# A change to a kernel

A Trainium2 kernel in raw Bass. Each change is traced through the code before it is run; then its result is given, and at the end why.

## The inputs

From the reference program:

~~~python
kernel_name = 'mk_seq_postln_d1_jaxref_r8_5696b8'
~~~

The reference program's inputs, by name, type and shape:

~~~text
L0_attn_x: float32 [8, 512, 128]
L0_attn_Wq: float32 [128, 128]
L0_attn_Wk: float32 [128, 128]
L0_attn_Wv: float32 [128, 128]
L0_attn_Wo: float32 [128, 128]
L0_ffn_gate_weight: float32 [8, 128]
L0_ffn_W1: float32 [8, 128, 512]
L0_ffn_b1: float32 [8, 512]
L0_ffn_W2: float32 [8, 512, 128]
L0_ffn_b2: float32 [8, 128]
L0_ffn_Ws1: float32 [128, 512]
L0_ffn_bs1: float32 [512]
L0_ffn_Ws2: float32 [512, 128]
L0_ffn_bs2: float32 [128]
~~~

## The kernel

This version passes the check below. Parts that the changes do not touch are left out, as marked.

~~~python
from contextlib import ExitStack
import concourse.bass as bass
from concourse import mybir
ALU = mybir.AluOpType
ACT = mybir.ActivationFunctionType
AX = mybir.AxisListType
F32 = mybir.dt.float32
F32R = mybir.dt.float32r
BF16 = mybir.dt.bfloat16
U32 = mybir.dt.uint32
I32 = mybir.dt.int32
DEBUG = False
P = 128
NB = 8
S = 512
D = 128
NH = 16
DK = 8
NG = 4
NC = S // P
NE = 8
NX = NE + 1
F = 512
NF = F // P
TOK = NB * S
NCH = TOK // P
TOPK = 2 * TOK
EPS = 1e-5
SCALE = DK ** -0.5
NEG = -1e30
# ... lines 31 to 49 stand in the diff
    v, h, y = work[:, 0, :], work[:, 1, :], work[:, 2, :]
    nc.vector.tensor_scalar(v, var, EPS, None, ALU.add)
    dve.drain()
    nc.vector.tensor_scalar(h.bitcast(U32), v.bitcast(U32), 1, None, ALU.logical_shift_right)
    dve.drain()
    nc.vector.tensor_scalar(y.bitcast(I32), h.bitcast(I32), -1.0, float(0x5F3759DF), ALU.mult, ALU.add)
    dve.drain()
    for _ in range(3):
        nc.vector.tensor_tensor(h, y, y, ALU.mult)
        dve.drain()
        nc.vector.tensor_tensor(h, h, v, ALU.mult)
        dve.drain()
        nc.vector.tensor_scalar(h, h, -0.5, 1.5, ALU.mult, ALU.add)
        dve.drain()
# ... lines 64 to 100 stand in the diff
            return ctx.enter_context(nc.sbuf_tensor(name, shape, dt))
        def sem(name):
            return ctx.enter_context(nc.semaphore(name))
        idb = sb("idb", [P, P], BF16)
        maskb = sb("maskb", [P, P], BF16)
# ... lines 106 to 127 stand in the diff
        xn = sb("xn", [P, NC, D])
        res = sb("res", [P, NC, D])
        bst = sb("bst", [P, NC, 6])
        bag = sb("bag", [P, NC, 2])
        nw = sb("nw", [P, 4, NC])
        x1T = sb("x1T", [P, S])
        lg = sb("lg", [P, NC, NE])
# ... lines 135 to 156 stand in the diff
        pv_done = sem("pv_done")
        o_out = sem("o_out")
        v_done, v_out = sem("v_done"), sem("v_out")
        ot_done, ot_out = sem("ot_done"), sem("ot_out")
        at_done, at_out = sem("at_done"), sem("at_out")
        wo_done, r_done, n_done = sem("wo_done"), sem("r_done"), sem("n_done")
# ... lines 163 to 229 stand in the diff
                sp.wait_ge(lg_fin, 8)
                sp.dma_start(out.rearrange("(c p) d -> p c d", p=P), x1[:]).then_inc(xr_in, 16)
                sp.dma_start(dbg, score[:]).then_inc(xr_in, 16)
                sp.wait_ge(xr_in, 160)
        @block.gpsimd
# ... lines 235 to 254 stand in the diff
                s, k = at
                g, u = divmod(s, 4)
                if has(t, 0) and u == 0 and k == 0 and g > 0:
                    mask(t, g - 1)
                if has(t, 0) and at == (15, 1):
                    mask(t, NG - 1)
                if has(t, 2) and at in SUM_AT:
# ... lines 262 to 280 stand in the diff
                for i in range(NC):
                    blk = pexp[:, g % 2, :, SEG[i]:SEG[i] + P]
                    nc.gpsimd.affine_select(out=blk, in_=blk, compare_op=ALU.is_ge, fill=0.0, base=0,
                                            pattern=[[0, 4], [1, P]], channel_multiplier=-1).then_inc(p_masked, 1)
            def body(t):
                for s in range(16):
                    for k in range(2):
                        place(t, (s, k))
            bodies(nc.gpsimd, body)
        @block.scalar
        def _(act):
            def exponentials(t, s, k):
                g, u = divmod(s, 4)
                act.wait_ge(b_done, 48 * t + 3 * s + k + 1)
                if k == 0 and u == 0 and (g > 1 or later(t, 0)):
                    act.wait_ge(pv_done, 4 * t + g - 1)
                blocks = BSTEPS[k]
                first, width = SEG[blocks[0]], sum(S - P * i for i in blocks)
# ... lines 299 to 317 stand in the diff
                    act.wait_ge(at_done, t)
                    nc.scalar.activation(attnT[:], ps[:, MISC, :], ACT.Copy).then_inc(at_out, 1)
                if has(t, -1) and at == XT_AT:
                    act.wait_ge(xt_done, t)
                    if later(t, -1):
                        act.wait_ge(x1l_done, t - 1)
                    nc.scalar.activation(x1T[:], ps[:, MISC, :], ACT.Copy).then_inc(xt_out, 1)
                    nc.scalar.activation(x1h[:, bass.ds((t - 1) * S, S)], ps[:, MISC, :], ACT.Copy).then_inc(xt_out, 1)
# ... lines 326 to 339 stand in the diff
                    if u == 0 and g > 1 and has(t, 0):
                        act.wait_ge(pv_done, 4 * t + g - 1)
                        if g == 2 and later(t, 0):
                            act.wait_ge(ot_done, 2 * t)
                        nc.scalar.activation(oT[:, g - 2, :], ps[:, 6, :], ACT.Copy).then_inc(o_out, 1)
                    if u == 0 and g < 2 and has(t, -1):
                        act.wait_ge(pv_done, 4 * t + g - 1)
                        nc.scalar.activation(oT[:, 2 + g, :], ps[:, 6, :], ACT.Copy).then_inc(o_out, 1)
                    for k in range(3):
                        if has(t, 0):
                            exponentials(t, s, k)
                        if k < 2:
                            place(t, (s, k))
# ... lines 353 to 388 stand in the diff
                if i == 0:
                    pe.wait_ge(p_masked, 16 * t + 4 * g + 4)
                    if g > 0 or later(t, 0):
                        pe.wait_ge(o_out, 4 * t + g)
                    if g == 0:
                        pe.wait_ge(v_out, t + 1)
                for j in range(4):
                    last = nc.tensor.matmul(ps[32 * j:32 * j + 32, 6, P * i:S], vaug[:, i, 4 * g + j, :],
                                            pexp[:, g % 2, j, SEG[i]:SEG[i] + S - P * i], start=(i == 0), stop=(i == NC - 1),
# ... lines 398 to 440 stand in the diff
                                                start=True, stop=True)
# ... lines 442 to 483 stand in the diff
                for s in range(16):
                    g, u = divmod(s, 4)
                    for k in range(3):
                        if has(t, 0):
                            exponents(t, s, k)
                        if k < 2:
                            maxima(t, s, k)
                            place(t, (s, k))
                    if g > 0 and has(t, 0):
                        values(t, g - 1, u)
                    if g == 0 and has(t, -1):
                        values(t - 1, NG - 1, u)
# ... lines 496 to 521 stand in the diff
                    dve.wait_ge(ot_done, 2 * (t - 1) + half + 1)
                    if half == 0 and later(t, -1):
                        dve.wait_ge(at_done, t - 1)
                    sums = ps[:, MISC, 0:8 * 36].rearrange("p (c h k) -> p c h k", c=2, k=9)
                    nc.vector.reciprocal(rec[:], sums[:, :, :, 8])
                    dve.drain()
                    nc.vector.tensor_tensor(attn[:, 2 * half:2 * half + 2, :].rearrange("p c (h d) -> p c h d", d=DK),
                                            sums[:, :, :, 0:DK], rec[:].unsqueeze(3).to_broadcast([P, 2, NH, DK]),
                                            ALU.mult).then_inc(ot_out, 1)
                    dve.drain()
                if has(t, -1) and at == WO_AT:
                    dve.wait_ge(wo_done, t)
                    dve.wait_ge(xr_in, 16 * t)
                    nc.vector.tensor_tensor(res[:].rearrange("p c d -> p (c d)"), ps[:, MISC, :],
                                            xres[:].rearrange("p c d -> p (c d)"), ALU.add).then_inc(r_done, 1)
                    dve.drain()
                    for c in range(NC):
                        nc.vector.bn_stats(bst[:, c, :], res[:, c, :])
                    dve.drain()
                    for c in range(NC):
                        nc.vector.bn_aggr(bag[:, c, :], bst[:, c, :])
                    dve.drain()
# ... lines 544 to 547 left out
                    for c in range(NC):
                        last = nc.vector.tensor_scalar(xn[:, c, :], res[:, c, :], bag[:, c, 0:1], y[:, c:c + 1],
                                                       ALU.subtract, ALU.mult)
                    last.then_inc(n_done, 1)
                if has(t, -1) and at == LG_AT:
# ... lines 553 to 555 left out
                    dve.drain()
                    nc.vector.tensor_tensor(lg[:], logits, lsm[:, 0, :].unsqueeze(2).to_broadcast([P, NC, NE]),
                                            ALU.subtract).then_inc(lg_sub, 1)
                    dve.wait_ge(lg_exp, t)
                    nc.vector.tensor_reduce(lsm[:, 1, :], lg[:], AX.X, ALU.add)
                    dve.drain()
                    nc.vector.reciprocal(lsm[:, 0, :], lsm[:, 1, :])
                    dve.drain()
                    dst = score[:, bass.ds((t - 1) * NC, NC), :]
                    nc.vector.tensor_tensor(dst, lg[:], lsm[:, 0, :].unsqueeze(2).to_broadcast([P, NC, NE]),
                                            ALU.mult).then_inc(lg_fin, 1)
# ... lines 567 to 572 stand in the diff
            bodies(nc.vector, body)
def experts(nc, kept):
    (w1, w2, sele_f, id_sb, b1_sb, b2_sb, x1, x1h, x1l, score, out) = (
        kept[k] for k in ("w1", "w2", "sele_f", "id_sb", "b1_sb", "b2_sb", "x1", "x1h", "x1l", "score", "out"))
# ... lines 577 to 580 left out
    with ctx:
        def sb(name, shape, dt=F32):
            return ctx.enter_context(nc.sbuf_tensor(name, shape, dt))
        def sem(name):
            return ctx.enter_context(nc.semaphore(name))
        ones = sb("ones", [P, P])
        before = sb("before", [P, P])
        ones_row = sb("ones_row", [P, NS])
        thr, trial, cand, need = (sb(n, [P, 1]) for n in ("thr", "trial", "cand", "need"))
        count = sb("count", [P, 1])
# ... lines 591 to 594 left out
        gate = sb("gate", [P, NCH, NE])
# ... lines 596 to 601 left out
        acc = sb("acc", [P, TOK])
# ... lines 603 to 606 left out
        part = sb("part", [P, 2, S])
# ... lines 608 to 611 left out
        pe_ps = ctx.enter_context(nc.psum_tensor("pe_ps", [P, 8, 512], F32))
# ... lines 613 to 624 left out
        def after(eng, signal, value):
            if not isinstance(value, int) or value > 0:
                eng.wait_ge(signal, value)
# ... lines 628 to 635 left out
        def _(sp):
# ... lines 637 to 653 left out
        def _(pool):
# ... lines 655 to 658 left out
            nc.gpsimd.affine_select(out=before[:], in_=before[:], compare_op=ALU.is_gt, fill=0.0, base=0,
                                    pattern=[[1, P]], channel_multiplier=-1).then_inc(built, 1)
# ... lines 661 to 670 left out
        def _(act):
# ... lines 672 to 674 left out
            def expert(e, buf):
                for t in range(NT):
                    u = NT * e + t
                    for f in range(NF):
                        act.wait_ge(up_done, NF * u + f + 1)
# ... lines 680 to 682 left out
                    if not isinstance(e, int) or e > 0:
                        act.wait_ge(g_done, u - NT + 1)
                        act.wait_ge(y_done, u - 1)
                        nc.scalar.activation(gbc[:, t % 2, :], pe_ps[:, 6, :], ACT.Copy).then_inc(g_out, 1)
            all_experts(nc.scalar, expert)
        @block.tensor
        def _(pe):
            pe.wait_ge(built, 1)
            for k in range(BITS + 1):
                pe.wait_ge(counted, k + 1)
                nc.tensor.matmul(pe_ps[:, 7, 0:1], ones[:], count[:], start=True, stop=True).then_inc(totalled, 1)
            pe.wait_ge(eq_done, 1)
            nc.tensor.matmul(pe_ps[:, 5, 0:NS], ones[:], equal[:].rearrange("p e c -> p (e c)"), start=True, stop=True)
            nc.tensor.matmul(pe_ps[:, 6, 0:NS], before[:], equal[:].rearrange("p e c -> p (e c)"),
                             start=True, stop=True).then_inc(eq_sums, 1)
# ... lines 698 to 704 stand in the diff
                u = NT * e + t
                after(pe, y_done, u - 1)
                n = 0
                for f in range(NF):
                    w = slice(P * f, P * (f + 1))
                    pe.wait_ge(hl_done, NF * u + f + 1)
                    for a, b in ((w2h, hh), (w2l, hh), (w2h, hl)):
                        last = nc.tensor.matmul(pe_ps[:, 4 + t % 2, :], a[:, buf, w], b[:, t % 2, f, :],
                                                start=(n == 0), stop=(n == 3 * NF - 1))
                        n += 1
                last.then_inc(down_done, 1)
            def final(t):
# ... lines 717 to 723 stand in the diff
                for t in range(NT):
                    u = NT * e + t
                    for f in range(NF):
# ... lines 727 to 729 left out
                        for n, (a, b) in enumerate(((w1h, x1h), (w1l, x1h), (w1h, x1l))):
                            last = nc.tensor.matmul(pe_ps[:, f, :], a[:, buf, w], b[:, xs], start=(n == 0), stop=(n == 2))
                        last.then_inc(up_done, 1)
# ... lines 733 to 749 left out
        def _(dve):
            def split(e, buf):
# ... lines 752 to 758 left out
                for w, hi, lo in ((0, w1h, w1l), (1, w2h, w2l)):
                    last = nc.vector.tensor_tensor(lo[:, buf, :], w_stage[:, w, :], hi[:, buf, :].bitcast(F32), ALU.subtract)
# ... lines 761 to 763 left out
            flat = score[:].rearrange("p c e -> p (c e)")
# ... lines 765 to 810 left out
            def final(t):
                dve.wait_ge(fin_tr, t + 1)
                rows = res2[:, NC * t:NC * (t + 1), :].rearrange("p c d -> p (c d)")
# ... lines 814 to 821 left out
            def expert(e, buf):
                for t in range(NT):
                    u = NT * e + t
                    after(dve, down_done, u - 1)
                    for f in range(NF + 1):
# ... lines 827 to 829 left out
                        if f > 0:
                            dve.wait_ge(hh_done, NF * u + f)
                            nc.vector.tensor_tensor(hl[:, t % 2, f - 1, :], h[:, f - 1, :],
                                                    hh[:, t % 2, f - 1, :].bitcast(F32), ALU.subtract).then_inc(hl_done, 1)
# ... lines 834 to 845 left out
            dve.drain()
            y = rstd(nc, dve, bag2[:, :, 1], nw2)
            for c in range(NCH):
                last = nc.vector.tensor_scalar(res2[:, c, :], res2[:, c, :], bag2[:, c, 0:1], y[:, c:c + 1],
                                               ALU.subtract, ALU.mult)
                if c % NC == NC - 1:
                    last.then_inc(fin_ready, 1)
def rope_tables():
    import numpy as np
    pos = np.arange(S, dtype=np.float32)
# ... lines 856 to 862 stand in the diff
    import numpy as np
    import concourse.bacc as bacc
# ... lines 865 to 871 stand in the diff
    w2 = np.concatenate([f["Ws2"][None], f["W2"]], 0).reshape(NX, NF, P, D).transpose(2, 0, 1, 3).reshape(P, NX * F)
    b1 = np.concatenate([f["bs1"][None], f["b1"]], 0).reshape(NX * NF, P).T
    b2 = np.concatenate([f["bs2"][None], f["b2"]], 0).T
    cos, sin = rope_tables()
    selo = np.zeros((P, 36), np.float32)
    for j in range(4):
        for c in range(9):
            selo[32 * j + c, 9 * j + c] = 1.0
# ... lines 880 to 889 stand in the diff
    aps = {k: nc.dram_tensor(k, v.shape, mybir.dt.from_np(v.dtype), kind="ExternalInput").ap() for k, v in arrays.items()}
    out = nc.dram_tensor("y", (TOK, D), F32, kind="ExternalOutput").ap()
    dbg = nc.dram_tensor("dbg", (P, NCH, NE), F32, kind="ExternalOutput").ap() if DEBUG else None
# ... lines 893 to 895 left out
~~~

## The check

Each version is built for the chip and then run in the instruction-level simulator with its race detector on. The run must end, and the outputs must be finite and agree with the reference within bounds. A version can fail by a data race, a semaphore race, a deadlock, NaN or inf, wrong values, a read of memory that it has not written, or a refusal by the build. The simulator fills memory that was never written with NaN and refuses most reads of bytes that still belong to an earlier tile.

## Change 1, to the kernel above

~~~diff
--- before.py
+++ after.py
@@ -31,19 +31,29 @@
 SEG = {0: 0, 1: 512, 3: 896, 2: 1024}
 SEGW = 1280
 BSTEPS = [(0,), (1, 3), (2,)]
-Q_AT, QS_AT, K_AT, KS_AT, M0_AT, V_AT = (0, 0), (0, 1), (1, 0), (1, 1), (2, 0), (4, 0)
-OT_AT, AT_AT, WO_AT, M1_AT, XT_AT, LG_AT = ((5, 0), (6, 0)), (7, 0), (8, 0), (9, 0), (11, 0), (12, 0)
-PROJ_AT = (Q_AT, QS_AT, K_AT, KS_AT)
-M_AT = (M0_AT, M1_AT)
-SUM_AT, HI_AT, LO_AT = ((1, 0), (2, 0)), ((3, 0), (3, 1)), ((4, 0), (4, 1))
+MROW = 3 * P // 4
+SUM_AT, HI_AT, LO_AT = ((11, 0), (12, 0)), ((1, 1), (2, 0)), ((2, 1), (3, 0))
+MISC_USERS = (
+    ("m1", 0, (1, 0)), ("v", 0, (4, 0)), ("m2", 0, (5, 0)), ("ot0", -1, (5, 1)), ("ot1", -1, (6, 1)), ("at", -1, (7, 1)),
+    ("wo", -1, (8, 1)), ("m3", 0, (9, 0)), ("proj0", 2, (10, 0)), ("proj1", 2, (10, 1)), ("proj2", 2, (11, 0)),
+    ("proj3", 2, (11, 1)), ("xt", -1, (12, 1)), ("m0", 1, (13, 0)), ("lg", -1, (14, 1)))
+MISC_AT = {name: at for name, _, at in MISC_USERS}
+V_AT, AT_AT, WO_AT, XT_AT, LG_AT = (MISC_AT[k] for k in ("v", "at", "wo", "xt", "lg"))
+OT_AT = (MISC_AT["ot0"], MISC_AT["ot1"])
+PROJ_AT = tuple(MISC_AT[f"proj{w}"] for w in range(4))
+M_AT = {MISC_AT[f"m{g}"]: g for g in range(NG)}
+LATE = (("wo", D), ("gw", NE), ("ident", P), ("selo", 36), ("heads", 4), ("minus", 1), ("b1", NX * NF), ("b2", NX))
 def has(t, lag):
     return not isinstance(t, int) or 0 <= t + lag < NB
 def later(t, lag):
     return not isinstance(t, int) or t + lag > 0
+def group_after(t, g, ahead):
+    lag, g = divmod(g + ahead, NG)
+    return (lag, g) if has(t, lag) else None
 def maxima_of(t, s, k):
-    lag, g = (1, 2 + s // 4) if s < 8 else (2, (s - 8) // 4)
-    if not has(t, lag):
+    if (which := group_after(t, s // 4, 2)) is None:
         return None
+    lag, g = which
     jp, i = divmod(2 * (s % 4) + k, NC)
     return lag, g, jp, i, 8 * g + 4 * jp + i
 def rstd(nc, dve, var, work):
@@ -64,37 +74,32 @@
         nc.vector.tensor_tensor(y, y, h, ALU.mult)
         dve.drain()
     return y
-def moe_layer(nc, xT, xr, wqT, wqsT, wkT, wksT, wvT, woT, gwT, w1, w2, b1, b2, cosT, sinT, ident, selo, sele, out, dbg=None):
+def moe_layer(nc, xT, xr, early, late, w1, w2, sele, out, dbg=None):
     ctx = ExitStack()
     with ctx:
         def sb(name, shape, dt=F32):
             return ctx.enter_context(nc.sbuf_tensor(name, shape, dt))
         def sem(name):
             return ctx.enter_context(nc.semaphore(name))
-        wproj = sb("wproj", [P, 5, D])
-        wo_sb = sb("wo_sb", [P, D])
-        gw_sb = sb("gw_sb", [P, NE])
-        cos_sb = sb("cos_sb", [P, S])
-        sin_sb = sb("sin_sb", [P, S])
-        id_sb = sb("id_sb", [P, P])
-        selo_sb = sb("selo_sb", [P, 36])
+        early_sb = sb("early_sb", [P, 5 * D + 2 * S])
+        wproj = early_sb[:, 0:5 * D].rearrange("p (w d) -> p w d", w=5)
+        cos_sb, sin_sb = early_sb[:, 5 * D:5 * D + S], early_sb[:, 5 * D + S:]
+        late_sb = sb("late_sb", [P, sum(w for _, w in LATE)])
+        wo_sb, gw_sb, id_sb, selo_sb, heads, minus, b1_sb, b2_sb = (
+            late_sb[:, sum(w for _, w in LATE[:k]):sum(w for _, w in LATE[:k + 1])] for k in range(len(LATE)))
         sele_f = sb("sele_f", [NE, NE * P])
-        b1_sb = sb("b1_sb", [P, NX * NF])
-        b2_sb = sb("b2_sb", [P, NX])
         x1 = sb("x1", [P, NCH, D])
         x1h = sb("x1h", [P, TOK], F32R)
         x1l = sb("x1l", [P, TOK], F32R)
         score = sb("score", [P, NCH, NE])
-        loaded = sem("loaded")
-        loads = ((wproj[:, 0, :], wqT), (wproj[:, 1, :], wqsT), (wproj[:, 2, :], wkT), (wproj[:, 3, :], wksT),
-                 (wproj[:, 4, :], wvT), (wo_sb[:], woT), (gw_sb[:], gwT), (cos_sb[:], cosT), (sin_sb[:], sinT),
-                 (id_sb[:], ident), (selo_sb[:], selo), (sele_f[:], sele), (b1_sb[:], b1), (b2_sb[:], b2))
+        loaded, loaded_late = sem("loaded"), sem("loaded_late")
         attention(nc, locals())
         experts(nc, locals())
 def attention(nc, kept):
-    (xT, xr, wproj, wo_sb, gw_sb, cos_sb, sin_sb, id_sb, selo_sb, x1, x1h, x1l, score, loaded, loads, out, dbg) = (
-        kept[k] for k in ("xT", "xr", "wproj", "wo_sb", "gw_sb", "cos_sb", "sin_sb", "id_sb", "selo_sb", "x1", "x1h",
-                          "x1l", "score", "loaded", "loads", "out", "dbg"))
+    (xT, xr, early, late, sele, early_sb, late_sb, sele_f, wproj, wo_sb, gw_sb, cos_sb, sin_sb, id_sb, selo_sb, heads, minus,
+     x1, x1h, x1l, score, loaded, loaded_late, out, dbg) = (kept[k] for k in (
+         "xT", "xr", "early", "late", "sele", "early_sb", "late_sb", "sele_f", "wproj", "wo_sb", "gw_sb", "cos_sb", "sin_sb",
+         "id_sb", "selo_sb", "heads", "minus", "x1", "x1h", "x1l", "score", "loaded", "loaded_late", "out", "dbg"))
     ctx = ExitStack()
     with ctx:
         def sb(name, shape, dt=F32):
@@ -106,22 +111,17 @@
         xq = sb("xq", [P, S])
         xv = sb("xv", [P, S])
         xres = sb("xres", [P, NC, D])
-        minus = sb("minus", [P, 1])
         rot = sb("rot", [P, 2, S])
         rsum = sb("rsum", [P, 2, S])
-        den_hi = sb("den_hi", [P, 2, S], F32R)
-        den_lo = sb("den_lo", [P, 2, S], F32R)
-        qa = sb("qa", [P, NG, S], F32R)
-        ka = sb("ka", [P, NG, S], F32R)
-        qb = sb("qb", [P, NG, S], F32R)
-        kb = sb("kb", [P, NG, S], F32R)
+        den = sb("den", [P, 4, S], F32R)
+        qk = sb("qk", [P, NG + 2, S], F32R)
+        km = sb("km", [P, NG, 4, S], F32R)
+        idr = sb("idr", [P, P], F32R)
         vaug = sb("vaug", [P, NC, NH, 32])
         pexp = sb("pexp", [P, 2, 4, SEGW])
         oT = sb("oT", [P, NG, S])
-        rmax = sb("rmax", [P, NC, NH])
-        mT = [sb(f"mT{k}", [NH // 2, S]) for k in range(2)]
-        m_hi = [sb(f"m_hi{k}", [NH // 2, S], F32R) for k in range(2)]
-        m_lo = [sb(f"m_lo{k}", [NH // 2, S], F32R) for k in range(2)]
+        rmax = sb("rmax", [P, 2, NC, 4])
+        rmax2 = sb("rmax2", [P, NC, P], F32R)
         rec = sb("rec", [P, 2, NH])
         attn = sb("attn", [P, NC, D])
         attnT = sb("attnT", [P, S])
@@ -135,22 +135,21 @@
         lsm = sb("lsm", [P, 2, NC])
         ps = ctx.enter_context(nc.psum_tensor("ps", [P, 8, 512], F32))
         MISC = 7
-        ready = sem("ready")
+        ready, stacks_ready = sem("ready"), sem("stacks_ready")
         xq_in, xv_in, xr_in = sem("xq_in"), sem("xv_in"), sem("xr_in")
         proj_done = sem("proj_done")
         rope_mul = sem("rope_mul")
         rope_sum = sem("rope_sum")
         rope_hi = sem("rope_hi")
         rope_lo = sem("rope_lo")
-        fill_a = [sem(f"fill_a{g}") for g in range(NG)]
-        fill_b = [sem(f"fill_b{g}") for g in range(NG)]
-        fill_m = [sem(f"fill_m{g}") for g in range(NG)]
+        fill = [sem(f"fill{g}") for g in range(NG)]
+        zeroed = sem("zeroed")
+        km_dve, km_act = sem("km_dve"), sem("km_act")
+        m_split = sem("m_split")
+        m_tr = sem("m_tr")
+        m_out = sem("m_out")
         a_done = sem("a_done")
         a_max = sem("a_max")
-        mt_done = sem("mt_done")
-        mt_out = sem("mt_out")
-        mhi_done = sem("mhi_done")
-        mlo_done = sem("mlo_done")
         b_done = sem("b_done")
         b_exp = sem("b_exp")
         p_masked = sem("p_masked")
@@ -163,67 +162,56 @@
         xt_done, xt_out, x1_kept = sem("xt_done"), sem("xt_out"), sem("x1_kept")
         x1l_done = sem("x1l_done")
         lg_done, lg_sub, lg_exp, lg_fin = sem("lg_done"), sem("lg_sub"), sem("lg_exp"), sem("lg_fin")
-        k_rows = sem("k_rows")
         sp_step, pool_step = sem("sp_step"), sem("pool_step")
-        READY = 1
         block = ctx.enter_context(nc.Block())
         def bodies(eng, body):
-            body(-2)
-            body(-1)
-            body(0)
-            with eng.Fori(1, NB - 3) as t:
+            for t in range(-2, 2):
                 body(t)
-            body(NB - 3)
-            body(NB - 2)
-            body(NB - 1)
-            body(NB)
+            with eng.Fori(2, NB - 2) as t:
+                body(t)
+            for t in range(NB - 2, NB + 1):
+                body(t)
         @block.sync
         def _(sp):
-            for dst, src in loads:
-                sp.dma_start(dst, src).then_inc(loaded, 16)
+            sp.dma_start(early_sb[:], early).then_inc(loaded, 16)
+            sp.dma_start(xq[:], xT[:, 0:S]).then_inc(xq_in, 16)
+            sp.dma_start(late_sb[:], late).then_inc(loaded_late, 16)
+            sp.dma_start(sele_f[:], sele).then_inc(loaded_late, 16)
             def after(signal, value):
                 sp.wait_ge(signal, value)
                 sp.sem_inc(sp_step, 1)
             def body(t):
                 for g in range(NG):
-                    if has(t, 1):
-                        if has(t, 0):
-                            after(b_done, 48 * t + 12 * g + 12)
-                        after(fill_a[g], 96 * (t + 2))
-                        sp.dma_start(qb[:, g, :].bitcast(F32), qa[:, g, :].bitcast(F32)).then_inc(fill_b[g], 16)
-                        sp.dma_start(kb[:, g, :].bitcast(F32), ka[:, g, :].bitcast(F32)).then_inc(fill_b[g], 16)
-                        half, row = divmod(4 * g, NH // 2)
-                        after(mlo_done, 2 * (t + 1) + half + 1)
-                        after(fill_b[g], 32 * (t + 2))
-                        sp.dma_start(qb[3:P:32, g, :].bitcast(F32), m_hi[half][row:row + 4, :].bitcast(F32)).then_inc(fill_m[g], 16)
-                        sp.dma_start(qb[7:P:32, g, :].bitcast(F32), m_lo[half][row:row + 4, :].bitcast(F32)).then_inc(fill_m[g], 16)
-                    if has(t, 2):
-                        if has(t, 1):
-                            after(a_done, 32 * (t + 1) + 8 * g + 8)
-                        if g == 0:
-                            after(rope_lo, 2 * (t + 3))
-                            sp.wait_ge(k_rows, 1)
-                        for which, stack in ((0, qa), (1, ka)):
-                            parts = (den_hi, den_lo, den_hi) if which == 0 else (den_hi, den_hi, den_lo)
-                            for r, part in enumerate(parts):
-                                sp.dma_start(stack[r:P:4, g, :].bitcast(F32),
-                                             part[32 * g:32 * g + 32, which, :].bitcast(F32)).then_inc(fill_a[g], 16)
-                    if g == 0 and has(t, 3):
-                        if later(t, 3):
-                            after(proj_done, 4 * (t + 3))
-                        sp.dma_start(xq[:], xT[:, bass.ds((t + 3) * S, S)]).then_inc(xq_in, 16)
+                    if (which := group_after(t, g, 3)) is not None:
+                        lag, to = which
+                        if later(t, lag):
+                            after(b_done, 48 * (t + lag - 1) + 12 * to + 12)
+                        if later(t, lag) or to >= 2:
+                            after(km_dve, 8 * (t + lag) + 2 * to - 2)
+                            after(km_act, 8 * (t + lag) + 2 * to - 2)
+                        elif to == 0:
+                            after(stacks_ready, 1)
+                        if to == 0:
+                            after(rope_lo, 2 * (t + lag + 1))
+                        rows = slice(32 * to, 32 * to + 32)
+                        step = NG + to % 2 - to
+                        for r, (first, apart) in enumerate(((1, 1), (0, 2), (1, 2))):
+                            sp.dma_start(qk[32 * r:32 * r + 32, to:to + step + 1:step, :].bitcast(F32),
+                                         den[rows, first:first + apart + 1:apart, :].bitcast(F32)).then_inc(fill[to], 16)
+                    if g == 0 and has(t, 2) and later(t, 2):
+                        after(proj_done, 4 * (t + 2))
+                        sp.dma_start(xq[:], xT[:, bass.ds((t + 2) * S, S)]).then_inc(xq_in, 16)
+                    if g == 0 and has(t, -1):
+                        if later(t, -1):
+                            after(r_done, t - 1)
+                        sp.dma_start(xres[:], xr[bass.ds((t - 1) * S, S), :].rearrange("(c p) d -> p c d", p=P)).then_inc(xr_in, 16)
                     if g == 1 and has(t, 1):
                         if later(t, 1):
                             after(v_done, t + 1)
                         sp.dma_start(xv[:], xT[:, bass.ds((t + 1) * S, S)]).then_inc(xv_in, 16)
-                    if g == 3 and has(t, 0):
-                        if later(t, 0):
-                            after(r_done, t)
-                        sp.dma_start(xres[:], xr[bass.ds(t * S, S), :].rearrange("(c p) d -> p c d", p=P)).then_inc(xr_in, 16)
                 if has(t, -1):
                     after(n_done, t)
                     sp.dma_start(x1[:, bass.ds((t - 1) * NC, NC), :], xn[:]).then_inc(x1_kept, 16)
-            sp.dma_start(xq[:], xT[:, 0:S]).then_inc(xq_in, 16)
             bodies(nc.sync, body)
             if DEBUG:
                 sp.wait_ge(x1_kept, 128)
@@ -235,20 +223,13 @@
         def _(pool):
             nc.gpsimd.memset(idb[:], 0.0)
             nc.gpsimd.memset(maskb[:], 0.0)
+            nc.gpsimd.memset(rmax2[:].bitcast(F32), 0.0)
             nc.gpsimd.memset(vaug[:], 0.0)
-            nc.gpsimd.memset(qa[:].bitcast(F32), 0.0)
+            nc.gpsimd.memset(qk[:, 0:NG, :].bitcast(F32), 0.0)
             pool.drain()
             nc.gpsimd.affine_select(out=idb[:], in_=idb[:], compare_op=ALU.not_equal, fill=1.0, base=0,
                                     pattern=[[-1, P]], channel_multiplier=1)
-            nc.gpsimd.affine_select(out=maskb[:], in_=maskb[:], compare_op=ALU.is_ge, fill=NEG, base=0,
-                                    pattern=[[-1, P]], channel_multiplier=1)
             nc.gpsimd.memset(vaug[:, :, :, 8:9], 1.0)
-            nc.gpsimd.memset(minus[:], 0.0)
-            for row in [32 * j + r for j in range(4) for r in (3, 7)]:
-                pool.drain()
-                nc.gpsimd.affine_select(out=minus[:], in_=minus[:], compare_op=ALU.not_equal, fill=-1.0, base=-row,
-                                        pattern=[[0, 1]], channel_multiplier=1)
-            pool.drain()
             nc.gpsimd.affine_select(out=maskb[:], in_=maskb[:], compare_op=ALU.is_ge, fill=NEG, base=0,
                                     pattern=[[-1, P]], channel_multiplier=1).then_inc(ready, 1)
             def place(t, at):
@@ -262,19 +243,22 @@
                     n, w = t + 2, SUM_AT.index(at)
                     pool.wait_ge(rope_mul, 4 * n + 2 * w + 2)
                     nc.gpsimd.tensor_tensor(rsum[:, w, :], rot[:, 0, :], rot[:, 1, :], ALU.add).then_inc(rope_sum, 1)
-                if has(t, 2) and at in LO_AT:
-                    n, w = t + 2, LO_AT.index(at)
+                if has(t, 1) and at in LO_AT:
+                    n, w = t + 1, LO_AT.index(at)
                     pool.wait_ge(rope_hi, 2 * n + w + 1)
-                    nc.gpsimd.tensor_tensor(den_lo[:, w, :], rsum[:, w, :], den_hi[:, w, :].bitcast(F32),
+                    nc.gpsimd.tensor_tensor(den[:, 3 * w, :], rsum[:, w, :], den[:, 1 + w, :].bitcast(F32),
                                             ALU.subtract).then_inc(rope_lo, 1)
+                if u == 1 and k == 0 and (which := group_after(t, g, 3)) is not None and later(t, which[0]):
+                    lag, to = which
+                    pool.wait_ge(b_done, 48 * (t + lag - 1) + 12 * to + 12)
+                    pool.sem_inc(pool_step, 1)
+                    pool.drain()
+                    nc.gpsimd.memset(qk[MROW:P, to, :].bitcast(F32), 0.0).then_inc(zeroed, 1)
+                    pool.drain()
                 if has(t, -1) and at == (XT_AT[0] + 1, 0):
                     pool.wait_ge(xt_out, 2 * t)
                     nc.gpsimd.tensor_tensor(x1l[:, bass.ds((t - 1) * S, S)], x1T[:],
                                             x1h[:, bass.ds((t - 1) * S, S)].bitcast(F32), ALU.subtract).then_inc(x1l_done, 1)
-                if has(t, 1) and (s - 1, k) in M_AT:
-                    half = M_AT.index((s - 1, k))
-                    pool.wait_ge(mt_out, 4 * (t + 1) + 2 * half + 2)
-                    nc.gpsimd.tensor_tensor(m_lo[half][:], mT[half][:], m_hi[half][:].bitcast(F32), ALU.subtract).then_inc(mlo_done, 1)
             def mask(t, g):
                 pool.wait_ge(b_exp, 48 * t + 12 * g + 12)
                 pool.sem_inc(pool_step, 1)
@@ -299,19 +283,26 @@
                 nc.scalar.activation(pexp[:, g % 2, u, first:first + width], ps[:, 4 + (3 * s + k) % 2, 0:width],
                                      ACT.Exp, scale=SCALE).then_inc(b_exp, 1)
             def place(t, at):
-                if has(t, 2) and at in HI_AT:
-                    n, w = t + 2, HI_AT.index(at)
+                s, k = at
+                if has(t, 1) and at in HI_AT:
+                    n, w = t + 1, HI_AT.index(at)
                     act.wait_ge(rope_sum, 2 * n + w + 1)
-                    if w == 0 and later(t, 2):
+                    if w == 0 and later(t, 1):
                         for g in range(NG):
-                            act.wait_ge(fill_a[g], 96 * n)
-                    nc.scalar.activation(den_hi[:, w, :], rsum[:, w, :], ACT.Copy).then_inc(rope_hi, 1)
+                            act.wait_ge(fill[g], 48 * n)
+                    nc.scalar.activation(den[:, 1 + w, :], rsum[:, w, :], ACT.Copy).then_inc(rope_hi, 1)
+                if s % 4 in (2, 3) and k == 0 and (which := group_after(t, s // 4, 3)) is not None:
+                    lag, g = which
+                    j = 2 * (s % 4) - 3
+                    act.wait_ge(fill[g], 48 * (t + lag + 1))
+                    nc.scalar.activation(km[:, g, j, :], qk[:, NG + g % 2, :].bitcast(F32), ACT.Copy,
+                                         scale=heads[:, j:j + 1]).then_inc(km_act, 1)
                 if has(t, 0) and at == V_AT:
                     act.wait_ge(v_done, t + 1)
                     if later(t, 0):
                         act.wait_ge(pv_done, 4 * t)
                     else:
-                        act.wait_ge(ready, READY)
+                        act.wait_ge(ready, 1)
                     nc.scalar.activation(vaug[:, :, :, 0:DK], ps[:, MISC, :].rearrange("p (c h d) -> p c h d", c=NC, d=DK),
                                          ACT.Copy).then_inc(v_out, 1)
                 if has(t, -1) and at == AT_AT:
@@ -326,14 +317,11 @@
                 if has(t, -1) and at == LG_AT:
                     act.wait_ge(lg_sub, t)
                     nc.scalar.activation(lg[:], lg[:], ACT.Exp).then_inc(lg_exp, 1)
-                if has(t, 1) and at in M_AT:
-                    half = M_AT.index(at)
-                    act.wait_ge(mt_done, 2 * (t + 1) + half + 1)
-                    if later(t, 1):
-                        for g in (2 * half, 2 * half + 1):
-                            act.wait_ge(fill_m[g], 32 * (t + 1))
-                    nc.scalar.activation(mT[half][:], ps[0:NH // 2, MISC, :], ACT.Copy).then_inc(mt_out, 1)
-                    nc.scalar.activation(m_hi[half][:], ps[0:NH // 2, MISC, :], ACT.Copy).then_inc(mt_out, 1)
+                if at in M_AT and has(t, int(M_AT[at] == 0)):
+                    g = M_AT[at]
+                    count = 4 * (t + (g == 0)) + g + 1
+                    act.wait_ge(m_tr, count)
+                    nc.scalar.activation(qk[MROW:P, g, :], ps[MROW:P, MISC, :], ACT.Copy).then_inc(m_out, 1)
             def body(t):
                 for s in range(16):
                     g, u = divmod(s, 4)
@@ -353,36 +341,36 @@
             bodies(nc.scalar, body)
         @block.tensor
         def _(pe):
-            pe.wait_ge(loaded, 16 * len(loads))
-            pe.wait_ge(ready, READY)
+            pe.wait_ge(loaded, 16)
             def maxima(t, s, k):
                 if (step := maxima_of(t, s, k)) is None:
                     return
                 lag, g, jp, i, number = step
-                if i == 0 and jp == 0:
-                    pe.wait_ge(fill_a[g], 96 * (t + lag + 1))
+                if i == 0:
+                    pe.wait_ge(km_dve, 8 * (t + lag) + 2 * g + jp + 1)
+                    pe.wait_ge(km_act, 8 * (t + lag) + 2 * g + jp + 1)
+                    if jp == 0 and later(t, lag):
+                        pe.wait_ge(zeroed, 4 * (t + lag - 1) + g + 1)
                 if later(t, lag) or number >= 2:
                     pe.wait_ge(a_max, 32 * (t + lag) + number - 1)
                 bank = 2 * (number % 2)
                 for j in range(2):
-                    row = 32 * (2 * jp + j)
-                    nc.tensor.matmul(ps[:, bank + j, 0:P * (i + 1)], qa[row:row + 32, g, P * i:P * (i + 1)],
-                                     ka[row:row + 32, g, 0:P * (i + 1)], start=True, stop=False)
+                    nc.tensor.matmul(ps[:, bank + j, 0:P * (i + 1)], qk[:, g, P * i:P * (i + 1)],
+                                     km[:, g, 2 * jp + j, 0:P * (i + 1)], start=True, stop=False)
                 for j in range(2):
                     last = nc.tensor.matmul(ps[:, bank + j, P * i:P * (i + 1)], idb[:], maskb[:], start=False, stop=True)
                 last.then_inc(a_done, 1)
             def exponents(t, s, k):
                 g, u = divmod(s, 4)
                 if u == 0 and k == 0:
-                    pe.wait_ge(fill_b[g], 32 * (t + 1))
-                    pe.wait_ge(fill_m[g], 32 * (t + 1))
-                row, step = 32 * u, 3 * s + k
+                    pe.wait_ge(m_out, 4 * t + g + 1)
+                step = 3 * s + k
                 if later(t, 0) or step >= 2:
                     pe.wait_ge(b_exp, 48 * t + step - 1)
                 at = 0
                 for i in BSTEPS[k]:
-                    last = nc.tensor.matmul(ps[:, 4 + step % 2, at:at + S - P * i], kb[row:row + 32, g, P * i:P * (i + 1)],
-                                            qb[row:row + 32, g, P * i:S], start=(at == 0), stop=True, skip_group_check=True)
+                    last = nc.tensor.matmul(ps[:, 4 + step % 2, at:at + S - P * i], km[:, g, u, P * i:P * (i + 1)],
+                                            qk[:, g, P * i:S], start=(at == 0), stop=True, skip_group_check=True)
                     at += S - P * i
                 last.then_inc(b_done, 1)
             def values(t, g, i):
@@ -398,43 +386,46 @@
                                             skip_group_check=True)
                 if i == NC - 1:
                     last.then_inc(pv_done, 1)
+            def wait_misc_free(t, at):
+                users = [(name, t + lag) for name, lag, _ in MISC_USERS if has(t, lag)]
+                before = [(name, t + lag - 1) for name, lag, _ in MISC_USERS if has(t, lag - 1)]
+                me = next(k for k, (name, _) in enumerate(users) if MISC_AT[name] == at)
+                past = before + users[:me]
+                if not past:
+                    return
+                name, n = past[-1]
+                if name[0] == "m":
+                    pe.wait_ge(m_out, 4 * n + int(name[1]) + 1)
+                elif name == "v":
+                    pe.wait_ge(v_out, n + 1)
+                elif name[:2] == "ot":
+                    pe.wait_ge(ot_out, 2 * n + int(name[2]) + 1)
+                elif name == "at":
+                    pe.wait_ge(at_out, n + 1)
+                elif name == "wo":
+                    pe.wait_ge(r_done, n + 1)
+                elif name[:4] == "proj":
+                    pe.wait_ge(rope_mul, 4 * n + int(name[4]) + 1)
+                elif name == "xt":
+                    pe.wait_ge(xt_out, 2 * n + 2)
+                else:
+                    pe.wait_ge(lg_sub, n + 1)
             def place(t, at):
                 if has(t, 2) and at in PROJ_AT:
                     n, w = t + 2, PROJ_AT.index(at)
                     if w == 0:
                         pe.wait_ge(xq_in, 16 * (n + 1))
-                        if has(t, -2):
-                            pe.wait_ge(lg_sub, t - 1)
-                        elif has(t, 0):
-                            pe.wait_ge(mt_out, 4 * (t + 1))
-                        elif later(t, 2):
-                            pe.wait_ge(rope_mul, 4 * n)
-                    else:
-                        pe.wait_ge(rope_mul, 4 * n + w)
+                    wait_misc_free(t, at)
                     nc.tensor.matmul(ps[:, MISC, :], wproj[:, w, :], xq[:], start=True, stop=True).then_inc(proj_done, 1)
-                if has(t, 1) and at in M_AT:
-                    half = M_AT.index(at)
-                    pe.wait_ge(a_max, 32 * (t + 1) + 16 * (half + 1))
-                    if half == 0:
-                        if has(t, 2):
-                            pe.wait_ge(rope_mul, 4 * (t + 3))
-                        else:
-                            pe.wait_ge(lg_sub, t - 1)
-                    elif has(t, -1):
-                        pe.wait_ge(r_done, t)
-                    elif has(t, 0):
-                        pe.wait_ge(v_out, t + 1)
-                    else:
-                        pe.wait_ge(mt_out, 4 * (t + 1) + 2)
+                if at in M_AT and has(t, int(M_AT[at] == 0)):
+                    g = M_AT[at]
+                    wait_misc_free(t, at)
+                    pe.wait_ge(m_split, 4 * (t + (g == 0)) + g + 1)
                     for c in range(NC):
-                        last = nc.tensor.transpose(ps[0:NH // 2, MISC, P * c:P * (c + 1)],
-                                                   rmax[:, c, 8 * half:8 * half + 8], id_sb[:])
-                    last.then_inc(mt_done, 1)
+                        last = nc.tensor.matmul(ps[:, MISC, P * c:P * (c + 1)], rmax2[:, c, :], idr[:], start=True, stop=True)
+                    last.then_inc(m_tr, 1)
                 if has(t, 0) and at == V_AT:
-                    if has(t, 1):
-                        pe.wait_ge(mt_out, 4 * (t + 1) + 2)
-                    else:
-                        pe.wait_ge(lg_sub, t - 1)
+                    wait_misc_free(t, at)
                     pe.wait_ge(xv_in, 16 * (t + 1))
                     for c in range(NC):
                         last = nc.tensor.matmul(ps[:, MISC, P * c:P * (c + 1)], xv[:, P * c:P * (c + 1)], wproj[:, 4, :],
@@ -442,42 +433,37 @@
                     last.then_inc(v_done, 1)
                 if has(t, -1) and at in OT_AT:
                     half = OT_AT.index(at)
+                    wait_misc_free(t, at)
                     if half == 0:
                         pe.wait_ge(o_out, 4 * t)
-                        if has(t, 0):
-                            pe.wait_ge(v_out, t + 1)
-                        else:
-                            pe.wait_ge(lg_sub, t - 1)
-                    else:
-                        pe.wait_ge(ot_out, 2 * (t - 1) + 1)
                     for c in range(2):
                         for g in range(NG):
                             to = (c * NG + g) * 36
                             last = nc.tensor.matmul(ps[:, MISC, to:to + 36], oT[:, g, P * (2 * half + c):P * (2 * half + c + 1)],
-                                                    selo_sb[:], start=True, stop=True)
+                                                    selo_sb, start=True, stop=True)
                     last.then_inc(ot_done, 1)
                 if has(t, -1) and at == AT_AT:
-                    pe.wait_ge(ot_out, 2 * t)
+                    wait_misc_free(t, at)
                     for c in range(NC):
-                        last = nc.tensor.transpose(ps[:, MISC, P * c:P * (c + 1)], attn[:, c, :], id_sb[:])
+                        last = nc.tensor.transpose(ps[:, MISC, P * c:P * (c + 1)], attn[:, c, :], id_sb)
                     last.then_inc(at_done, 1)
                 if has(t, -1) and at == WO_AT:
-                    pe.wait_ge(at_out, t)
+                    wait_misc_free(t, at)
                     for c in range(NC):
-                        last = nc.tensor.matmul(ps[:, MISC, P * c:P * (c + 1)], attnT[:, P * c:P * (c + 1)], wo_sb[:],
+                        last = nc.tensor.matmul(ps[:, MISC, P * c:P * (c + 1)], attnT[:, P * c:P * (c + 1)], wo_sb,
                                                 start=True, stop=True)
                     last.then_inc(wo_done, 1)
                 if has(t, -1) and at == XT_AT:
+                    wait_misc_free(t, at)
                     pe.wait_ge(n_done, t)
-                    if has(t, 1):
-                        pe.wait_ge(mt_out, 4 * (t + 2))
                     for c in range(NC):
-                        last = nc.tensor.transpose(ps[:, MISC, P * c:P * (c + 1)], xn[:, c, :], id_sb[:])
+                        last = nc.tensor.transpose(ps[:, MISC, P * c:P * (c + 1)], xn[:, c, :], id_sb)
                     last.then_inc(xt_done, 1)
                 if has(t, -1) and at == LG_AT:
+                    wait_misc_free(t, at)
                     pe.wait_ge(xt_out, 2 * t)
                     for c in range(NC):
-                        last = nc.tensor.matmul(ps[:, MISC, NE * c:NE * (c + 1)], x1T[:, P * c:P * (c + 1)], gw_sb[:],
+                        last = nc.tensor.matmul(ps[:, MISC, NE * c:NE * (c + 1)], x1T[:, P * c:P * (c + 1)], gw_sb,
                                                 start=True, stop=True)
                     last.then_inc(lg_done, 1)
             def body(t):
@@ -496,26 +482,45 @@
             bodies(nc.tensor, body)
         @block.vector
         def _(dve):
-            dve.wait_ge(ready, READY)
-            nc.vector.tensor_copy(ka[:].rearrange("p g n -> p (g n)"), minus[:].to_broadcast([P, NG * S])).then_inc(k_rows, 1)
-            dve.wait_ge(loaded, 16 * len(loads))
+            dve.wait_ge(loaded, 16)
+            dve.wait_ge(ready, 1)
+            dve.wait_ge(loaded_late, 32)
+            nc.vector.tensor_copy(idr[:], id_sb)
+            nc.vector.tensor_copy(qk[:, NG:, :].rearrange("p g n -> p (g n)"), minus.to_broadcast([P, 2 * S]))\
+              .then_inc(stacks_ready, 1)
             def maxima(t, s, k):
                 if (step := maxima_of(t, s, k)) is None:
                     return
                 lag, g, jp, i, number = step
                 dve.wait_ge(a_done, 32 * (t + lag) + number + 1)
-                if number % 16 == 0 and later(t, lag):
-                    dve.wait_ge(mt_done, 2 * (t + lag - 1) + number // 16 + 1)
                 bank = 2 * (number % 2)
-                nc.vector.tensor_reduce(rmax[:, i, 4 * g + 2 * jp:4 * g + 2 * jp + 2],
+                nc.vector.tensor_reduce(rmax[:, g % 2, i, 2 * jp:2 * jp + 2],
                                         ps[:, bank:bank + 2, 0:P * (i + 1)], AX.X, ALU.max).then_inc(a_max, 1)
+            def split_maxima(t, g, ahead):
+                if (which := group_after(t, g, ahead)) is None:
+                    return
+                lag, g = which
+                dve.drain()
+                if later(t, lag) or g > 0:
+                    dve.wait_ge(m_tr, 4 * (t + lag) + g)
+                nc.vector.tensor_copy(rmax2[:, :, MROW:MROW + 4], rmax[:, g % 2, :, :])
+                dve.drain()
+                nc.vector.tensor_tensor(rmax2[:, :, MROW + 4:MROW + 8], rmax[:, g % 2, :, :],
+                                        rmax2[:, :, MROW:MROW + 4].bitcast(F32), ALU.subtract).then_inc(m_split, 1)
             def place(t, at):
+                s, k = at
+                if s % 4 in (2, 3) and k == 0 and (which := group_after(t, s // 4, 3)) is not None:
+                    lag, g = which
+                    j = 2 * (s % 4) - 4
+                    dve.wait_ge(fill[g], 48 * (t + lag + 1))
+                    nc.vector.tensor_scalar(km[:, g, j, :], qk[:, NG + g % 2, :].bitcast(F32), heads[:, j:j + 1], None,
+                                            ALU.mult).then_inc(km_dve, 1)
                 if has(t, 2) and at in PROJ_AT:
                     n, w = t + 2, PROJ_AT.index(at)
                     dve.wait_ge(proj_done, 4 * n + w + 1)
                     if w % 2 == 0 and (w == 2 or later(t, 2)):
                         dve.wait_ge(rope_sum, 2 * n + w // 2)
-                    nc.vector.tensor_tensor(rot[:, w % 2, :], ps[:, MISC, :], (cos_sb if w % 2 == 0 else sin_sb)[:],
+                    nc.vector.tensor_tensor(rot[:, w % 2, :], ps[:, MISC, :], cos_sb if w % 2 == 0 else sin_sb,
                                             ALU.mult).then_inc(rope_mul, 1)
                 if has(t, -1) and at in OT_AT:
                     half = OT_AT.index(at)
@@ -567,6 +572,8 @@
                     dve.drain()
             def body(t):
                 for s in range(16):
+                    if s % 4 == 0:
+                        split_maxima(t, s // 4, 1)
                     for k in range(2):
                         maxima(t, s, k)
                         place(t, (s, k))
@@ -698,7 +705,7 @@
             pe.wait_ge(gate_done, 1)
             for k in range(NT):
                 for c in range(NC):
-                    last = nc.tensor.transpose(pe_ps[0:NE, k, P * c:P * (c + 1)], gate[:, NC * k + c, :], id_sb[:])
+                    last = nc.tensor.transpose(pe_ps[0:NE, k, P * c:P * (c + 1)], gate[:, NC * k + c, :], id_sb)
                 last.then_inc(gt_tr, 1)
             pe.wait_ge(gt_lo, NT)
             def down(e, buf, t):
@@ -717,7 +724,7 @@
                 pe.wait_ge(acc_done, NT * (NE - 1) + t + 1)
                 after(pe, fin_in, t)
                 for c in range(NC):
-                    last = nc.tensor.transpose(pe_ps[:, 7, P * c:P * (c + 1)], acc[:, t * S + P * c:t * S + P * (c + 1)], id_sb[:])
+                    last = nc.tensor.transpose(pe_ps[:, 7, P * c:P * (c + 1)], acc[:, t * S + P * c:t * S + P * (c + 1)], id_sb)
                 last.then_inc(fin_tr, 1)
             def expert(e, buf):
                 pe.wait_ge(w_split, e + 1)
@@ -856,7 +863,7 @@
     rates = (np.float32(10000.0) ** (-(np.float32(2.0) * np.arange(DK // 2, dtype=np.float32)) / np.float32(DK))).astype(np.float32)
     ang = (pos[:, None] * rates[None, :]).astype(np.float32)
     cos, sin = np.cos(ang).astype(np.float32), np.sin(ang).astype(np.float32)
-    row = np.arange(P) % DK
+    row = np.arange(P) // 4 % DK
     sign = np.where(row % 2 == 0, -1.0, 1.0).astype(np.float32)
     return np.ascontiguousarray(cos[:, row // 2].T), np.ascontiguousarray(sin[:, row // 2].T * sign[:, None])
 def kernel(**inputs):
@@ -865,7 +872,9 @@
     from concourse.bass_utils import run_bass_kernel_spmd
     x = np.asarray(inputs["L0_attn_x"])
     flat = x.reshape(TOK, D)
-    swap = np.arange(D) ^ 1
+    g4, d8, j4 = np.meshgrid(np.arange(NG), np.arange(DK), np.arange(4), indexing="ij")
+    dense = ((4 * g4 + j4) * DK + d8).reshape(D)
+    other = dense ^ 1
     g = {k: np.asarray(inputs["L0_attn_" + k]) for k in ("Wq", "Wk", "Wv", "Wo")}
     f = {k: np.asarray(inputs["L0_ffn_" + k]) for k in ("gate_weight", "W1", "b1", "W2", "b2", "Ws1", "bs1", "Ws2", "bs2")}
     w1 = np.concatenate([f["Ws1"][None], f["W1"]], 0).transpose(1, 0, 2).reshape(D, NX * F)
@@ -880,10 +889,15 @@
     sele = np.zeros((NE, NE, P), np.float32)
     for e in range(NE):
         sele[e, e] = 1.0
+    row = np.arange(P)
+    wproj = np.concatenate([g["Wq"][dense].T, g["Wq"][other].T, g["Wk"][dense].T, g["Wk"][other].T, g["Wv"].T], 1)
+    heads = (row[:, None] % 4 == np.arange(4)).astype(np.float32)
+    minus = -((row >= MROW) & (row < MROW + 8)).astype(np.float32)[:, None]
+    parts = dict(wo=g["Wo"].T, gw=f["gate_weight"].T, ident=np.eye(P, dtype=np.float32), selo=selo, heads=heads,
+                 minus=minus, b1=b1, b2=b2)
     arrays = dict(
-        xT=flat.T, xr=flat, wqT=g["Wq"].T, wqsT=g["Wq"][swap].T, wkT=g["Wk"].T, wksT=g["Wk"][swap].T,
-        wvT=g["Wv"].T, woT=g["Wo"].T, gwT=f["gate_weight"].T, w1=w1, w2=w2, b1=b1, b2=b2,
-        cosT=cos, sinT=sin, ident=np.eye(P, dtype=np.float32), selo=selo, sele=sele.reshape(NE, NE * P),
+        xT=flat.T, xr=flat, early=np.concatenate([wproj, cos, sin], 1),
+        late=np.concatenate([parts[name] for name, _ in LATE], 1), w1=w1, w2=w2, sele=sele.reshape(NE, NE * P),
     )
     arrays = {k: np.ascontiguousarray(v) for k, v in arrays.items()}
     nc = bacc.Bacc("TRN2", target_bir_lowering=False, num_devices=1)
~~~

### Trace

1. Hunks in order.
 - Constants: MROW=96; new MISC_USERS slots, SUM/HI/LO places, `group_after`, `maxima_of`.
 - moe_layer: 14 loads become early_sb, late_sb and sele_f; semaphores loaded and loaded_late.
 - Tiles: den [P,4,S], qk [P,6,S], km [P,4,4,S], idr, rmax [P,2,NC,4], rmax2 replace qa/ka/qb/kb/mT/m_hi/m_lo.
 - Semaphores: fill[g], zeroed, km_dve, km_act, m_split, m_tr, m_out, stacks_ready.
 - `bodies`: -2..1 unrolled, Fori 2..5, then 6..8.
 - sync: three fills per group, xq and xres moved.
 - gpsimd: memsets, LO, zeroing of rows 96..127.
 - scalar: HI, km odd heads, m_out copy. tensor: full-height matmuls, `wait_misc_free`. vector: split_maxima, km even heads.
 - experts: id_sb without [:]. Host: permuted weights, heads, minus.

2. Loop range. Old code ran body(0), Fori(1, NB-3)=1..4, then 5,6,7,8. The new one runs -2,-1,0,1, Fori(2,6)=2..5, then 6,7,8. All trips are covered. Inside the loop lags run -1..2, so t+lag is 1..7 and `has` is true for each; `later(t,-1)` at t=2 gives 1>0, true.

3. Layout. den slots: HI writes 1+w (q hi 1, k hi 2), LO writes 3w (q lo 0, k lo 3). Fills: r=0 first=1, apart=1 gives slots 1,2 (qhi, khi); r=1 gives 0,2 (qlo, khi); r=2 gives 1,3 (qhi, klo). Destination slots are to and to+step=NG+to%2, with slice end to+step+1. Product: qhi·khi + qlo·khi + qhi·klo, as needed. DMA destination [32 partitions, 2, S] matches the source [32, 2, S]; slice 0:3:2 gives 0,2 and 1:4:2 gives 1,3.

4. Rows. dense order: within 32g, row 4d+j is head 4g+j, dimension d. heads[row,j]=row%4==j, and 32r offsets keep row%4. Rope: `np.arange(P) // 4 % DK` is d. Rows 96..103 of the k slot hold -1; heads keeps row 96+j and 100+j for j. rmax2 columns 96..99 are m_hi of head j, 100..103 the rest; after the transposing matmul rows 96..103 hold them. km[:,g,j] row 96+j = -1, so the exponent gets -(hi+lo). rmax[:, g%2, i, 2jp+j]: head 2jp+j. Correct.

5. Is rmax2's subtraction exact in F32R? `rmax2` hi is rounded, lo written rounded, idr is 1.0. rmax2 columns other than 96..103 are zero, from a Pool memset before ready, which dve awaits. The output rows 104..127 are zero, so copying ps[96:128] leaves qk rows zero. ACT starts at partition 96, a quadrant start. An F32R matmul whose memset was through a float32 view holds 0; fine.

6. k slots qk[:,4:6] are written -1 or 0 by the dve copy of minus over all rows, then fills overwrite rows 0..95. Sync waits stacks_ready 1 for `to==0`. For to=1 of batch 0 the queue order after that wait suffices. Fill of to=1 (slot 5) likewise.

7. First trips of fills. group_after(t,g,3): g=0 gives (0,3); g=1 gives (1,0); g=2 (1,1); g=3 (1,2). t=-1, g=1: lag 1, to 0, batch 0, later false: waits stacks_ready, then rope_lo 2. t=-1 g=3: to=2, waits km_dve 8*0+4-2=2, km_act 2. km increments per group: 2 by each engine, so group n=4b+g finishes at 8b+2g+2; the value 8b+2g-2 is group n-2's end. That frees slot g%2. For t=0,g=0: to=3, batch 0, waits 4: group 1 done. For batch 1 to=0: 6, group 2 of batch 0 done. Good.

8. Fill's WAR on qk[:,to]: last reader is exponents of batch b-1 group to, b_done 48(b-1)+12to+12. maxima reads earlier. Good. Is km's WAR closed? km[:,g,j] for batch b is written after fill[g] 48(b+1), which follows b_done of the old group. ACT reads the k slot as well. Good. fill[g] counts 3 DMAs x16=48; waits are at the full total, and the next fills of group g come after km counts. For the next fill of g: km_dve at group n-2 follows fill of n-2, not of n-4 directly, but dve is in order so fill[g] was already awaited. Race detector: den's WAR in HI waits all fill[g] 48n; LO writer Pool waits rope_hi, following HI w. LO w=0 writes den 0 after rope_hi(w=0), which waited. Fine.

9. Pool zeroing: rows 96..127 of qk[:,to] after b_done. Does maxima in batch b see zeros? PE waits zeroed 4(b-1)+g+1. Pool at s%4==1, later(t,lag): batch 1 to 0 first: count 1 = 4*0+0+1. Good. Then m_out's copy writes rows 96..: after m_tr, after m_split, after a_max of the group, after zeroed. Batch 0 rows were zeroed by the initial memset. Are rows 104..127 of maxima's km zero? minus is 0 there, and q is zero. Does the fill touch rows 96+? No, 0..95. Pool's partition start 96, count 32.

10. ACT order. HI_AT (1,1),(2,0): t, lag 1, n=t+1. rope sums for n come from SUM_AT (11,0),(12,0) at body n-2=t-1. rope_lo at LO (2,1),(3,0) in body t. Sync fill for to=0 at sync g=1 of body t: fine. km place at s=6 (g=1, s%4=2), to=0: fill awaited at s=6,7. Group 0 maxima: group_after(t, s//4, 2): s//4=2 gives lag 1, g=0, so s=8..11; jp=1 at s=10. km counts 8b+0+1 produced at s=6 (j=0 dve, j=1 act), and +2 at s=7 (j=2, 3). jp=0 uses heads 0,1; jp=1 uses 2,3. Good. At s=2,3 (g=0): to=3 of batch t; maxima of g=3 at s=4..7. Good.

11. Deadlock over fill WAR. to=0 of batch t+1 at s≥4 waits b_done 48t+12, done at s=3; PE produces it. Sync g=2: to=1 waits b_done 48t+24, done s=7; ACT km at s=10. Good; to=3 of batch t at s=2 waits b_done 48(t-1)+48, previous body. Exponents at group g wait m_out 4t+g+1. Group 0: m0 lag 1 at (13,0) of body t-1. m1 at (1,0): group 1 maxima at s=12..15 of t-1, split at s=0 (split_maxima(t,0,1) = lag 0,g=1). Good. m2 maxima s=0..3, split at s=4, m2 at (5,0). m3: maxima 4..7, split 8, m3 (9,0). m0: maxima 8..11, split 12, (13,0). Exponents of group 1 begin at s=4. Good.

12. PE order against dve: at (5,0) PE waits m_split, emitted by dve at s=4 before maxima. split waits m_tr 4b+g, the previous transpose, earlier. rmax slot g%2 written by maxima of g+2 after the same-engine reads; split's tensor_tensor reads rmax and a later tensor_reduce of g+2 writes it, same-engine WAR two groups apart. Split drains first, so maxima writes are visible.

13. Does dve stall on proj? PROJ_AT (10,0)..(11,1), Pool SUM (11,0) waits rope_mul 4n+2, SUM (12,0) waits 4n+4. dve w=2 at (11,0) waits rope_sum 2n+1; Pool place (11,0): waits rope_mul 4n+2, available after (10,1). rsum WAR: LO of the former batch reads rsum on Pool itself, and its completion comes back to Pool through rope_lo (sync, before the fills), fill[0] (dve) and rope_mul; ACT HI reads rsum[w], while the Pool rewrite follows LO which waited rope_hi. For k=0 at u=1: s=13, not 11. Good. Pool at (9,0) zeroing waits b_done 48t+24, past.
 First trip t=-2: PE waits xq_in 16, then proj. The next xq load at sync t=-1 g=0 waits proj_done 4. Good: has(t,2), later(-1,2).

14. MISC chain: users in time order: m1(1,0), v(4,0), m2(5,0), ot0(5,1), ot1(6,1), at(7,1), wo(8,1), m3(9,0), proj, xt(12,1), m0(13,0), lg(14,1). The list is sorted. Does before[-1] stay right? The filter has(t,lag-1) gives users of body t-1. Body 8: ot0 follows lg of 7. Symbolic t: has returns True. In body -1 proj0: before = proj of n=0 (lag 2-1=1, t=-1: batch 0) and m0 with has(-1,0) false; the last is proj3, n=t+lag-1=0, wait 4*0+4=4. Good. Body -1 m0: users before = proj3 n=1, wait rope_mul 8. Does proj3's `name[0]` clash? "m" only for m. Body 0 m1: before is m0 with n=0: m_out 1. lg wait: lg_sub n+1, where n=t-1 gives t. But lg after lg_sub: was at body 1 first; body 2 m1: before last lg n=0 gives 1. Good.
 The dve in proj reads ps MISC against "wo" r_done, where r_done increments on the MISC read. ot_out increments on the read. OK.

15. AT ordering on ACT: AT place(7,1) waits at_done; PE at (8,1) wo waits at_out. attnT readiness is via at_out. XT reads xn: n_done at dve (8,1). xn WAR: sync x1 store reads xn, x1_kept in omitted lines. At (12,1), `XT_AT[0]+1` gives Pool (13,0), where u=1,k=0: both blocks run. XT's wait on x1l_done t-1 is earlier. Now PE (13,0) m0 waits xt_out 2t. ACT issues xt at (12,1), and m0 copy at (13,0). Good.

16. xres: loaded at body t g=0 for batch t-1 after r_done t-1; dve waits xr_in 16t at WO. At t=1: load first, count 16. Sync queue position: g=0 first does fill for to=3, waiting km values of group 1 of batch t. Good. DEBUG counts unaffected.
 xv: unchanged. V at (4,0): xv loaded at sync g=1 of body t-1, good.

17. o_out: oT waits ot_done 2t at s=8 of body t (g==2) for batch t-1; ot1 at (6,1) PE. Good. OT needs o_out 4t at (5,1): the last, from ACT at s=4 (g=1, lag -1), which waits pv_done 4t; values(t-1,3,u) run at s 0..3. Good; formerly (5,0). ot0 count: o_out for batch t-1 total 4t. PE OT at (5,1) reads after. In oT WAR the g==2 copy of batch t is after ot_done 2t. Good.

18. Loaded by consumers: late_sb is read by ACT (heads) and PE (selo, id, wo). PE waits only loaded 16. heads on ACT: it waited fill[g], which came after stacks_ready on dve after loaded_late 32; transitive. PE's idr comes through m_split after dve's copy; idr's write precedes stacks_ready. id_sb on PE later is transitive through m_split. experts' b1_sb and sele_f are read by dve, after its own wait on loaded_late 32. PE's wait on ready for idb/maskb is removed: through km_dve, dve waited ready. vaug: ACT raises v_out at V_AT; values waits v_out. Good. Loaded_late 32 waits the total of both DMAs.

19. Hazard on ACT: vaug copy still waits ready. Pool's first affine_select on maskb removed as duplicate; a drain precedes it. The mask block uses the same ranges. Pool ready increments on the last affine_select; memset of vaug column 8 and idb select precede it with no drain in front: earlier code had drains before the final select. The Trainium skill says GpSimd queues are strict FIFO, yet cores run ahead individually; its completion step requires all eight cores of the instruction, and each core handles its share in order, so the last instruction's completion implies each core's earlier shares. All of them span 128 partitions. The race is thus closed.

20. dve drain gaps: idr copy then qk copy, stacks_ready on the second only. VectorE is FIFO, so completion covers the first. km_dve: reading qk slot. split's second tensor_tensor m_split follows drain. The F32R input to the tensor_scalar is bitcast. rmax2 WAR awaits m_tr.
 Two SBUF inputs both begin at partition 0.

21. a_max WAR on banks 0..3 and PSUM widths are unchanged; numbers: 8g+4jp+i, order g=0 first per batch (s=8 lag 1), so the count 32b+number holds: batch groups 0,1 in body b-1, 2,3 in body b.

22. SBUF: den 8K, qk 12K, km 32K, idr .5K, rmax2 2K = 54.5K, against old den 8K, four stacks 32K, mT/m_hi/m_lo 12K = 52K. Growth is small. Matmul operands are F32R pairs (km/qk, rmax2/idr). The mask matmul is BF16 as before. Is a start=True F32R matmul over 128 rows with idb legal? Same mix as earlier.

23. Rows 96.. of qk at the ACT write against fills: m_out batch b follows the fill. Pool zeroing next batch waits b_done. Exponents' read of m rows waits m_out. Fill of rows 0..95 and zeroing of rows 96..127 are disjoint. Maxima of the same group precede m_out: m_split follows a_max, following a_done. Closed.

24. Weighing: no fault was reached. The riskiest access is the ACT write into qk[96:128] of a live stack, closed by `act.wait_ge(m_tr, count)` behind m_split and a_max, and by `pe.wait_ge(m_out, 4 * t + g + 1)`. Transitive waits for late_sb are next. The forecast is a pass.

Verdict before the run: it passes the check (chance of passing: 79 in 100).

### Result

The version passed the check.

## Why change 1 passed

A near version failed with a data race:

~~~text
RaceCondition: Serialization hazard (Pool instruction with Q7 core 6 writing SBUF partitions 96-111 then Pool instruction with Q7 core 0 writing SBUF partitions 96-111): the earlier instruction is Pool instruction #25 and engine Pool is only synchronized with Pool instructions through #19 when the current instruction issues; two Q7 cores both reading, or both writing, the same 16 SBUF partitions at the same time can corrupt data and hang the Pool engine (seen on trn2 hardware). Make the Pool engine wait for the earlier instruction's completion before it issues the current one.
Earlier instruction:
[cut]
~~~

From that version to this one:

~~~diff
--- before.py
+++ after.py
@@ -35,5 +35,5 @@
 SUM_AT, HI_AT, LO_AT = ((11, 0), (12, 0)), ((1, 1), (2, 0)), ((2, 1), (3, 0))
 MISC_USERS = (
-    ("m1", 0, (1, 0)), ("v", 0, (2, 0)), ("m2", 0, (5, 0)), ("ot0", -1, (5, 1)), ("ot1", -1, (6, 1)), ("at", -1, (7, 1)),
+    ("m1", 0, (1, 0)), ("v", 0, (4, 0)), ("m2", 0, (5, 0)), ("ot0", -1, (5, 1)), ("ot1", -1, (6, 1)), ("at", -1, (7, 1)),
     ("wo", -1, (8, 1)), ("m3", 0, (9, 0)), ("proj0", 2, (10, 0)), ("proj1", 2, (10, 1)), ("proj2", 2, (11, 0)),
     ("proj3", 2, (11, 1)), ("xt", -1, (12, 1)), ("m0", 1, (13, 0)), ("lg", -1, (14, 1)))
@@ -252,5 +252,8 @@
                     lag, to = which
                     pool.wait_ge(b_done, 48 * (t + lag - 1) + 12 * to + 12)
+                    pool.sem_inc(pool_step, 1)
+                    pool.drain()
                     nc.gpsimd.memset(qk[MROW:P, to, :].bitcast(F32), 0.0).then_inc(zeroed, 1)
+                    pool.drain()
                 if has(t, -1) and at == (XT_AT[0] + 1, 0):
                     pool.wait_ge(xt_out, 2 * t)
@@ -498,8 +501,7 @@
                     return
                 lag, g = which
-                count = 4 * (t + lag) + g
+                dve.drain()
                 if later(t, lag) or g > 0:
-                    dve.wait_ge(m_tr, count)
-                dve.drain()
+                    dve.wait_ge(m_tr, 4 * (t + lag) + g)
                 nc.vector.tensor_copy(rmax2[:, :, MROW:MROW + 4], rmax[:, g % 2, :, :])
                 dve.drain()
~~~

The easiest place to break is the Pool's `nc.gpsimd.memset(qk[MROW:P, to, :].bitcast(F32), 0.0)`, with `MROW` = 96. Cores are counted from the operand's start partition, so core 0 writes partitions 96-111 here. In a Pool instruction starting at partition 0 and covering all 128, such as `rsum`, the low parts in `den` or the `affine_select` over `pexp`, core 6 serves 96-111.

The Trainium skill's GPSIMD page says consecutive Pool instructions are no barrier between cores. The message supplies the deciding rule: two Q7 cores both reading, or both writing, the same 16 partitions at once can corrupt data and hang the engine, so the Pool must wait for completion before issuing. Different bytes do not help, and `b_done` orders PE reads, but here does not reach the Pool's #25.

The near version lacked the `pool.drain()` on each side of this memset. Its message fits: core 6 wrote 96-111 in #25, then core 0 did, with the Pool synchronized only through #19. The memset is the later instruction: it is the only Pool compute instruction printed for the attention block that starts at partition 96, so the only one whose core 0 writes 96-111; #25 is not named. The drain before it closes that order. The drain after it closes the reverse pair, which no run shows. `pool.sem_inc(pool_step, 1)` alone is not a completion wait.

The trace in hindsight. The forecast was right, but the trace never met the main risk. Step 9 noted "partition start 96, count 32" and checked only batch order and bytes. Step 19 considered core order, but only for setup instructions that "span 128 partitions". Neither mentions the drains around the memset, and step 24 ranked the ACT write into `qk` as riskiest.

Step 14 is false at "lg_sub n+1, where n=t-1 gives t": `lg` is last in its body, so it is awaited only from the next one, with n = t-2 and value t-1. The step's own example at t=2 gives 1.

Step 15 left `x1_kept` to omitted lines. The pass settles in simulation the doubts about transitive waits on `late_sb` and about mixed operand legality; it settles nothing about the chip.

To carry over. When a change adds a Pool compute instruction whose operand starts at a nonzero partition, map its Q7 cores from that start and check for a completion wait or drain against neighbouring Pool instructions on both sides, even where their bytes are disjoint.
